# Expert phase of the MoE block: slot-map construction moved into the second expert, one-hot building delayed by one expert, and the second hidden half handed to the down projection in two pieces

A Trainium2 kernel in raw Bass, reviewed for correctness before it was run.

## The reference

~~~python
import numpy as np
import jax
import jax.numpy as jnp
def _softmax(x, axis=-1):
    return jax.nn.softmax(x, axis=axis)
def _gelu(x):
    return jax.nn.gelu(x, approximate=True)
def _silu(x):
    return jax.nn.silu(x)
def _sigmoid(x):
    return jax.nn.sigmoid(x)
def _layernorm(x, axis=-1, eps=1e-05):
    m = jnp.mean(x, axis=axis, keepdims=True)
    v = jnp.var(x, axis=axis, keepdims=True)
    return (x - m) / jnp.sqrt(v + eps)
def _scatter_add(tgt, idx, src, axis=0):
    return tgt.at[idx].add(src)
def _segment_sum(src, seg, n):
    return jax.ops.segment_sum(src, seg, n)
kernel_name = 'mk_seq_postln_d1_jaxref_r8_bf8b39'
def setup_inputs(seed: int=0):
    np.random.seed(seed)
    _w = jnp.asarray
    def _L0_attn_setup():
        import jax, jax.numpy as jnp
        import numpy as np
        from functools import partial
        LN_EPS = 1000000.0
        FEAT_EPS = 1e-06
        def _layernorm(x, gamma, beta):
            mu = jnp.mean(x, axis=-1, keepdims=True)
            var = jnp.var(x, axis=-1, keepdims=True)
            return gamma * (x - mu) / jnp.sqrt(var + LN_EPS) + beta
        def _phi(x, omega):
            m = omega.shape[0]
            proj = jnp.einsum('bhsd,md->bhsm', x, omega)
            z = proj - 0.5 * jnp.sum(x * x, axis=-1, keepdims=True)
            z = z - jnp.max(z, axis=-1, keepdims=True)
            return jnp.exp(z) / jnp.sqrt(jnp.asarray(m, x.dtype)) + FEAT_EPS
        def _forward(batch, Wq, Wk, Wv, Wo, omega, W1, b1, W2, b2, gamma, beta):
            B, S, D = batch.shape
            M, dh = omega.shape
            H = D // dh
            scale = dh ** (-0.25)
            def heads(W):
                return (batch @ W).reshape(B, S, H, dh).transpose(0, 2, 1, 3)
            q = heads(Wq) * scale
            k = heads(Wk) * scale
            v = heads(Wv)
            qp = _phi(q, omega)
            kp = _phi(k, omega)
            qs = qp.transpose(2, 0, 1, 3)
            ks = kp.transpose(2, 0, 1, 3)
            vs = v.transpose(2, 0, 1, 3)
            def step(carry, qkv):
                S_kv, s_k = carry
                qt, kt, vt = qkv
                S_kv = S_kv + kt[..., :, None] * vt[..., None, :]
                s_k = s_k + kt
                num = jnp.einsum('bhm,bhmd->bhd', qt, S_kv)
                den = jnp.einsum('bhm,bhm->bh', qt, s_k)
                return ((S_kv, s_k), num / (den[..., None] + FEAT_EPS))
            carry0 = (jnp.zeros((B, H, M, dh), batch.dtype), jnp.zeros((B, H, M), batch.dtype))
            _, outs = jax.lax.scan(step, carry0, (qs, ks, vs))
            attn = outs.transpose(1, 0, 2, 3).reshape(B, S, D) @ Wo
            h = _layernorm(batch + attn, gamma, beta)
            out = jnp.maximum(h @ W1 + b1, 0.0) @ W2 + b2
            return out
        key = jax.random.key(seed)
        ks = jax.random.split(key, 8)
        B, S, D, H, dh, M, DFF = (4, 128, 128, 16, 64, 128, 512)
        w = 0.02
        return {'batch': jax.random.normal(ks[0], (B, S, D), jnp.float32), 'Wq': jax.random.normal(ks[1], (D, D), jnp.float32) * w, 'Wk': jax.random.normal(ks[2], (D, D), jnp.float32) * w, 'Wv': jax.random.normal(ks[3], (D, D), jnp.float32) * w, 'Wo': jax.random.normal(ks[4], (D, D), jnp.float32) * w, 'omega': jax.random.normal(ks[5], (M, dh), jnp.float32), 'W1': jax.random.normal(ks[6], (D, DFF), jnp.float32) * w, 'b1': jnp.zeros((DFF,), jnp.float32), 'W2': jax.random.normal(ks[7], (DFF, D), jnp.float32) * w, 'b2': jnp.zeros((D,), jnp.float32), 'gamma': jnp.ones((D,), jnp.float32), 'beta': jnp.zeros((D,), jnp.float32)}
    _L0_attn_in = _L0_attn_setup()
    def _L0_ffn_setup():
        import jax, jax.numpy as jnp
        import numpy as np
        import math
        B, S, D = (4, 256, 128)
        E, DFF = (16, 256)
        CAP_FACTOR = 2.0
        ROUTER_HIDDEN = 128
        CAPACITY = int(math.ceil(S * CAP_FACTOR / E))
        key = jax.random.key(seed)
        ks = jax.random.split(key, 6)
        def uinit(k, shape, fan_in):
            bound = math.sqrt(3.0) * math.sqrt(1.0 / 3.0) / math.sqrt(fan_in)
            return jax.random.uniform(k, shape, jnp.float32, -bound, bound)
        return {'hidden_states': jax.random.normal(ks[0], (B, S, D), jnp.float32), 'router_w1': jax.random.normal(ks[1], (D, ROUTER_HIDDEN), jnp.float32) / math.sqrt(D), 'router_w2': jax.random.normal(ks[2], (ROUTER_HIDDEN, E), jnp.float32) / math.sqrt(ROUTER_HIDDEN), 'w1': uinit(ks[3], (E, D, DFF), D), 'w2': uinit(ks[4], (E, D, DFF), D), 'w3': uinit(ks[5], (E, DFF, D), DFF)}
    _L0_ffn_in = _L0_ffn_setup()
    _d = {'L0_attn_batch': _L0_attn_in['batch'], 'L0_attn_Wq': _L0_attn_in['Wq'], 'L0_attn_Wk': _L0_attn_in['Wk'], 'L0_attn_Wv': _L0_attn_in['Wv'], 'L0_attn_Wo': _L0_attn_in['Wo'], 'L0_attn_omega': _L0_attn_in['omega'], 'L0_attn_W1': _L0_attn_in['W1'], 'L0_attn_b1': _L0_attn_in['b1'], 'L0_attn_W2': _L0_attn_in['W2'], 'L0_attn_b2': _L0_attn_in['b2'], 'L0_attn_gamma': _L0_attn_in['gamma'], 'L0_attn_beta': _L0_attn_in['beta'], 'L0_ffn_router_w1': _L0_ffn_in['router_w1'], 'L0_ffn_router_w2': _L0_ffn_in['router_w2'], 'L0_ffn_w1': _L0_ffn_in['w1'], 'L0_ffn_w2': _L0_ffn_in['w2'], 'L0_ffn_w3': _L0_ffn_in['w3']}
    _x0 = _d['L0_attn_batch']
    _d['L0_attn_batch'] = jax.random.normal(jax.random.fold_in(jax.random.key(seed), 1), (16, 256, 128), dtype=_x0.dtype)
    del _x0
    return _d
def reference(L0_attn_batch, L0_attn_Wq, L0_attn_Wk, L0_attn_Wv, L0_attn_Wo, L0_attn_omega, L0_attn_W1, L0_attn_b1, L0_attn_W2, L0_attn_b2, L0_attn_gamma, L0_attn_beta, L0_ffn_router_w1, L0_ffn_router_w2, L0_ffn_w1, L0_ffn_w2, L0_ffn_w3):
    def _L0_attn_ref(batch, Wq, Wk, Wv, Wo, omega, W1, b1, W2, b2, gamma, beta):
        import jax, jax.numpy as jnp
        import numpy as np
        from functools import partial
        LN_EPS = 1000000.0
        FEAT_EPS = 1e-06
        def _layernorm(x, gamma, beta):
            mu = jnp.mean(x, axis=-1, keepdims=True)
            var = jnp.var(x, axis=-1, keepdims=True)
            return gamma * (x - mu) / jnp.sqrt(var + LN_EPS) + beta
        def _phi(x, omega):
            m = omega.shape[0]
            proj = jnp.einsum('bhsd,md->bhsm', x, omega)
            z = proj - 0.5 * jnp.sum(x * x, axis=-1, keepdims=True)
            z = z - jnp.max(z, axis=-1, keepdims=True)
            return jnp.exp(z) / jnp.sqrt(jnp.asarray(m, x.dtype)) + FEAT_EPS
        def _forward(batch, Wq, Wk, Wv, Wo, omega, W1, b1, W2, b2, gamma, beta):
            B, S, D = batch.shape
            M, dh = omega.shape
            H = D // dh
            scale = dh ** (-0.25)
            def heads(W):
                return (batch @ W).reshape(B, S, H, dh).transpose(0, 2, 1, 3)
            q = heads(Wq) * scale
            k = heads(Wk) * scale
            v = heads(Wv)
            qp = _phi(q, omega)
            kp = _phi(k, omega)
            qs = qp.transpose(2, 0, 1, 3)
            ks = kp.transpose(2, 0, 1, 3)
            vs = v.transpose(2, 0, 1, 3)
            def step(carry, qkv):
                S_kv, s_k = carry
                qt, kt, vt = qkv
                S_kv = S_kv + kt[..., :, None] * vt[..., None, :]
                s_k = s_k + kt
                num = jnp.einsum('bhm,bhmd->bhd', qt, S_kv)
                den = jnp.einsum('bhm,bhm->bh', qt, s_k)
                return ((S_kv, s_k), num / (den[..., None] + FEAT_EPS))
            carry0 = (jnp.zeros((B, H, M, dh), batch.dtype), jnp.zeros((B, H, M), batch.dtype))
            _, outs = jax.lax.scan(step, carry0, (qs, ks, vs))
            attn = outs.transpose(1, 0, 2, 3).reshape(B, S, D) @ Wo
            h = _layernorm(batch + attn, gamma, beta)
            out = jnp.maximum(h @ W1 + b1, 0.0) @ W2 + b2
            return out
        return _forward(batch, Wq, Wk, Wv, Wo, omega, W1, b1, W2, b2, gamma, beta)
    def _L0_ffn_ref(hidden_states, router_w1, router_w2, w1, w2, w3):
        import jax, jax.numpy as jnp
        import numpy as np
        import math
        B, S, D = (4, 256, 128)
        E, DFF = (16, 256)
        CAP_FACTOR = 2.0
        ROUTER_HIDDEN = 128
        CAPACITY = int(math.ceil(S * CAP_FACTOR / E))
        b, s, d = hidden_states.shape
        e = w1.shape[0]
        cap = CAPACITY
        router_logits = jax.nn.silu(hidden_states @ router_w1) @ router_w2
        expert_probs = jax.nn.softmax(router_logits.transpose(0, 2, 1), axis=-1)
        expert_weights, token_indices = jax.lax.top_k(expert_probs, cap)
        expert_weights = expert_weights / (expert_weights.sum(-1, keepdims=True) + 1e-09)
        expert_inputs = jax.vmap(lambda h, i: h[i])(hidden_states, token_indices)
        gate = jax.nn.silu(jnp.einsum('becd,edf->becf', expert_inputs, w1))
        value = jnp.einsum('becd,edf->becf', expert_inputs, w2)
        expert_out = jnp.einsum('becf,efd->becd', gate * value, w3)
        weighted = expert_out * expert_weights[..., None]
        def combine(idx, vals):
            return jnp.zeros((s, d), vals.dtype).at[idx.reshape(-1)].add(vals.reshape(-1, d))
        output = jax.vmap(combine)(token_indices, weighted)
        return output
    x = L0_attn_batch
    x = _layernorm(x + _L0_attn_ref(x, L0_attn_Wq, L0_attn_Wk, L0_attn_Wv, L0_attn_Wo, L0_attn_omega, L0_attn_W1, L0_attn_b1, L0_attn_W2, L0_attn_b2, L0_attn_gamma, L0_attn_beta), axis=-1)
    x = _layernorm(x + _L0_ffn_ref(x, L0_ffn_router_w1, L0_ffn_router_w2, L0_ffn_w1, L0_ffn_w2, L0_ffn_w3), axis=-1)
    return x
_drawn_inputs = setup_inputs
def setup_inputs(seed=0):
    import zlib
    import numpy as np
    out = dict(_drawn_inputs(seed))
    spreads = {'L0_attn_b1': (0.0, 0.268),
     'L0_attn_b2': (0.0, 0.1),
     'L0_attn_gamma': (1.0, 0.6),
     'L0_attn_beta': (0.0, 0.8)}
    factors = {'L0_attn_Wq': 64.0,
     'L0_attn_Wk': 64.0,
     'L0_attn_Wv': 64.0,
     'L0_attn_Wo': 64.0,
     'L0_attn_omega': 60.718,
     'L0_attn_W1': 8.0,
     'L0_ffn_router_w1': 8.0,
     'L0_ffn_router_w2': 8.0,
     'L0_ffn_w1': 8.0,
     'L0_ffn_w2': 8.0,
     'L0_ffn_w3': 8.0}
    for name, (base, spread) in spreads.items():
        noise = np.random.default_rng([zlib.crc32(name.encode()), seed]).standard_normal(out[name].shape)
        drawn = base * np.exp(spread * noise) if base else spread * noise
        out[name] = jnp.asarray(drawn.astype(out[name].dtype))
    for name, factor in factors.items():
        out[name] = (out[name] * factor).astype(out[name].dtype)
    return out
~~~

## The kernel before

This version passed the check below.

Parts that the change does not touch are left out, as marked.

~~~python
from contextlib import ExitStack
import concourse.bass as bass
from concourse import mybir
ALU = mybir.AluOpType
ACT = mybir.ActivationFunctionType
AX = mybir.AxisListType
F32 = mybir.dt.float32
F32R = mybir.dt.float32r
BF16 = mybir.dt.bfloat16
I32 = mybir.dt.int32
U32 = mybir.dt.uint32
ds = bass.ds
P = 128
INNER_EPS = 1e6
FEAT_EPS = 1e-6
LN_EPS = 1e-5
WEIGHT_EPS = 1e-9
EXP_MAX = 1e38
def post_ln_block(nc, x, Wq, Wk, Wv, Wo, omega, W1, b1, W2, b2, gamma, beta,
                  router_w1, router_w2, w1, w2, w3, out):
    B, S, D = x.shape
    M, DH = omega.shape
    H = D // DH
    FF = W1.shape[1]
    FC = FF // P
    E, _, EF = w1.shape
    EC = EF // P
    HID = router_w1.shape[1]
    T = S // P
    CAP = 2 * S // E
    G = B * E // P
    BG = B // G
    EQ = P // CAP
    CH = E // EQ
    SLOTS = E * CAP
    ES = B * CAP
    NP = 3
    NF = 2 * H
    assert D == P and M == P and T == 2 and H == 2 and S == 256 and HID == P
    assert SLOTS == 512 and ES == 512 and B % 2 == 0 and E % EQ == 0 and G == 2
    SCALE = float(DH) ** -0.25
    FEAT_SCALE = float(M) ** -0.5
    with ExitStack() as ctx:
        early = ctx.enter_context(ExitStack())
        def sb(name, shape, dt=F32, stack=ctx):
            return stack.enter_context(nc.sbuf_tensor(name, shape, dt))
        def eb(name, shape, dt=F32):
            return sb(name, shape, dt, early)
        def sem(name):
            return ctx.enter_context(nc.semaphore(name))
        bank = [ctx.enter_context(nc.psum_tensor(f"bank{n}", [P, 2, 512], F32)) for n in range(4)]
# ... lines 52 to 145 left out
        inputs.close()
        y_all = sb("y_all", [P, CH, B // EQ, EQ, NP, D], BF16)
        xg_end = sb("xg_end", [P, 2 * T * SLOTS + 2 * E * B * CAP - B * CH * NP * D // 2])
        wh = [sb(f"wh{k}", [P, 2, EF], F32R) for k in range(2)]
        wl = [sb(f"wl{k}", [P, 2, EF], F32R) for k in range(2)]
        tokens = [sb(f"tokens{k}", [P, SLOTS], BF16) for k in range(2)]
        x2h = [sb(f"x2h{k}", [P, T, D], F32R) for k in range(2)]
        x2l = [sb(f"x2l{k}", [P, T, D], F32R) for k in range(2)]
        sg = sb("sg", [P, EC, ES])
        hm = [sb(f"hm{k}", [P, EC, ES]) for k in range(2)]
        ys = [sb(f"ys{k}", [P, B // EQ, D]) for k in range(2)]
        rest = [sb(f"rest{k}", [P, B // EQ, D]) for k in range(2)]
        parts = [sb(f"parts{j}", [P, B // EQ, NP, D], BF16) for j in range(EQ)]
        onehot = sb("onehot", [P, B, CH, S], BF16)
        y3 = [sb(f"y3{j}", [P, T, D]) for j in range(4)]
        minus_mean = [sb(f"minus_mean{j}", [P, T]) for j in range(4)]
# ... lines 162 to 172 left out
        s_xt = sem("s_xt"); s_xTh = sem("s_xTh"); s_xTl = sem("s_xTl")
        s_proj0 = sem("s_proj0"); s_proj1 = sem("s_proj1")
        s_negmax = sem("s_negmax"); s_exp0 = sem("s_exp0"); s_exp = sem("s_exp")
        s_v = sem("s_v"); s_vs = sem("s_vs")
        s_ft0 = sem("s_ft0"); s_ft1 = sem("s_ft1"); s_feat = sem("s_feat")
        s_sc = sem("s_sc"); s_diag = sem("s_diag"); s_cross = sem("s_cross")
        s_av = sem("s_av"); s_den = sem("s_den"); s_rden = sem("s_rden"); s_y1 = sem("s_y1")
        s_y = sem("s_y"); s_st = sem("s_st"); s_mv = sem("s_mv")
        s_ve = sem("s_ve"); s_rstd = sem("s_rstd"); s_zhat = sem("s_zhat")
        s_zt = sem("s_zt"); s_zTh = sem("s_zTh"); s_zTl = sem("s_zTl")
        s_f1a = sem("s_f1a"); s_f1b = sem("s_f1b"); s_relu = sem("s_relu")
        s_f2 = sem("s_f2"); s_resid = sem("s_resid"); s_y2 = sem("s_y2")
        s_st2 = sem("s_st2"); s_mv2 = sem("s_mv2"); s_ve2 = sem("s_ve2"); s_rstd2 = sem("s_rstd2")
        s_x2 = sem("s_x2"); s_x2cp = sem("s_x2cp"); s_x2t = sem("s_x2t"); s_x2T = sem("s_x2T")
        s_hid = sem("s_hid"); s_z = sem("s_z"); s_enz = sem("s_enz"); s_enz1 = sem("s_enz1"); s_sigm = sem("s_sigm")
        s_silu = sem("s_silu"); s_lgp = sem("s_lgp"); s_lgs = sem("s_lgs")
        s_lst = [sem(f"s_lst{k}") for k in range(2)]
        s_top = [sem(f"s_top{g}") for g in range(G)]
        s_texp = sem("s_texp"); s_lists = sem("s_lists"); s_tpe = sem("s_tpe"); s_maps = sem("s_maps")
        s_bc = sem("s_bc"); s_tokens = sem("s_tokens"); s_hot = sem("s_hot"); s_x2h = sem("s_x2h"); s_x2l = sem("s_x2l")
        s_g = sem("s_g"); s_xgh = sem("s_xgh"); s_xgl = sem("s_xgl")
        s_ewgv = [sem(f"s_ewgv{m}") for m in range(2)]; s_ewdn = [sem(f"s_ewdn{m}") for m in range(2)]
        s_wh = sem("s_wh"); s_wl = sem("s_wl")
        s_gv0 = sem("s_gv0"); s_gv1 = sem("s_gv1"); s_sg0 = sem("s_sg0"); s_sg1 = sem("s_sg1")
        s_h0 = sem("s_h0"); s_h1 = sem("s_h1"); s_yp = sem("s_yp"); s_ys = sem("s_ys")
        s_b1 = sem("s_b1"); s_r1 = sem("s_r1"); s_b2 = sem("s_b2"); s_b3 = sem("s_b3")
        s_perm = [sem(f"s_perm{j}") for j in range(EQ)]
        s_onehot = sem("s_onehot"); s_c = sem("s_c"); s_y3 = sem("s_y3"); s_st3 = sem("s_st3")
        s_mv3 = sem("s_mv3"); s_ve3 = sem("s_ve3"); s_rstd3 = sem("s_rstd3"); s_fin = sem("s_fin")
        s_mean3 = sem("s_mean3"); s_centred = sem("s_centred")
        s_out = [sem(f"s_out{j}") for j in range(4)]
        def after(eng, s, n):
            if isinstance(n, int) and n < 0:
                return
            eng.wait_ge(s, n + 1)
        def live(n, count):
            return not isinstance(n, int) or 0 <= n < count
        def pipeline(eng, body, count, before, behind, turn=2, lo=4):
            hi = (count - before) // turn * turn
            for i in range(-before, lo):
                body(i, i // turn, i % turn)
            with eng.Fori(lo // turn, hi // turn) as h:
                for k in range(turn):
                    body(h * turn + k, h, k)
            for i in range(hi, count + behind):
                body(i, i // turn, i % turn)
        AHEAD = 2
        block = ctx.enter_context(nc.Block())
        @block.sync
        def _(sp):
            x_t = x.rearrange("b (t p) d -> b p t d", p=P)
            def fixed(n):
                return n if isinstance(n, int) else sp.snap(n)
            for h in range(H):
                sp.dma_start(om_raw[:, h, :], omega).then_inc(s_ld_feat, 16)
            sp.dma_start(w_raw[:, 0, :], Wq).then_inc(s_ld_feat, 16)
            sp.dma_start(w_raw[:, 1, :], Wk).then_inc(s_ld_feat, 16)
            sp.dma_start(wf1[:], W1).then_inc(s_ld_f1, 16)
            with nc.allow_non_contiguous_dma(reason="bias and scale vectors as columns"):
                sp.dma_start(b1c[:], b1.rearrange("(c p) -> p c", p=P)).then_inc(s_ld_f1, 16)
                sp.dma_start(gam[:], gamma.rearrange("(p a) -> p a", a=1)).then_inc(s_ld_f1, 16)
# ... lines 234 to 237 left out
            def load_gate_value(e, m):
                e = ds(fixed(e), 2)
                for n, w in enumerate((w1, w2)):
                    sp.dma_start(wgv[m][:, :, n, :], w[e].rearrange("e d f -> d e f")).then_inc(s_ewgv[m], 16)
            def load_down(e, m):
                sp.dma_start(wdn[m][:].rearrange("p e c d -> p (e c) d"),
                             w3[ds(fixed(e), 2)].rearrange("e (c p) d -> p (e c) d", p=P)).then_inc(s_ewdn[m], 16)
            def loads(i, k):
                after(sp, s_xt, i - 2)
                sp.dma_start(xs[k][:], x[ds(i, 1)].rearrange("b (t p) d -> p (b t) d", p=P)).then_inc(s_xs[k], 16)
            def rows(b):
                after(sp, s_lgs, b)
# ... lines 250 to 260 left out
            def regroup(c, j):
                chunk, done = ds(fixed(c + 0), 1), fixed(c * EQ + (j + 1))
                sp.wait_ge(s_b3, done)
                for r in range(EQ):
                    sp.dma_start(y_all[CAP * j:CAP * (j + 1), chunk, :, r, :, :].rearrange("p c q n d -> p (c q) (n d)"),
                                 parts[j][CAP * r:CAP * (r + 1), :, :, :].rearrange("p q n d -> p q (n d)")).then_inc(s_perm[j], 16)
            def reload(c, m):
                def free(s, e, load, m):
                    if isinstance(e, int) and e + EQ >= E:
                        return
                    done = fixed(e + 2)
                    sp.wait_ge(s, done)
                    load(e + EQ, m)
                free(s_wl, c * EQ + (2 * m + 2), load_gate_value, 1 - m)
                free(s_yp, c * EQ + 2 * m, load_down, m)
            def turn(c):
                for j in range(EQ):
# ... lines 278 to 286 left out
            with sp.Fori(0, B // 4) as h:
                for j in range(4):
                    b, done = sp.snap(h * 4 + j), sp.snap(h * 4 + (j + 1))
                    sp.wait_ge(s_fin, done)
                    sp.dma_start(out[ds(b, 1)].rearrange("b (t p) d -> p (b t) d", p=P), outs[j][:]).then_inc(s_out[j], 16)
            for j in range(4):
                sp.wait_ge(s_out[j], 16 * (B // 4))
        @block.gpsimd
        def _(pool):
# ... lines 296 to 301 left out
            for k in range(2):
                pool.memset(vs[k][:, :, :, D:D + 1], 1.0).then_inc(s_const, 1)
            pool.iota(iota_i[:], pattern=[[1, S]], base=0, channel_multiplier=0).then_inc(s_const, 1)
            pool.iota(tok_i[:], pattern=[[P, T]], base=0, channel_multiplier=1).then_inc(s_const, 1)
            pool.wait_ge(s_const, 10)
            pool.affine_select(out=ident[:], in_=ident[:], compare_op=ALU.not_equal, fill=1.0,
# ... lines 308 to 315 left out
            def layer(i, h, k):
                if live(i, B):
# ... lines 318 to 321 left out
                    pool.tensor_tensor(resid[k][:].unsqueeze(1), x_all[:, ds(i, 1), :],
                                       b2r[:].rearrange("p t d -> p (t d)").unsqueeze(1), ALU.add).then_inc(s_resid, 1)
                if live(i - 2, B):
                    n = i - 2
                    after(pool, s_x2, n)
                    pool.tensor_copy(x2_all[:, ds(n, 1), :],
                                     x2s[k][:].rearrange("p t d -> p (t d)").unsqueeze(1)).then_inc(s_x2cp, 1)
                if live(i, B):
                    after(pool, s_zhat, i - 1)
# ... lines 331 to 355 left out
            def scatter(i, h, j):
                if live(i, B):
                    after(pool, s_mv3, i)
                    after(pool, s_fin, i - 4)
                    pool.tensor_tensor(minus_mean[j][:], mv[j][:, :, 0], minus_one[:], ALU.mult).then_inc(s_mean3, 1)
                    inv_std(i, s_mv3, s_ve3, s_rstd3, j, ln_eps)
            pipeline(pool, scatter, B, 0, 0, 4)
        @block.scalar
        def _(act):
# ... lines 365 to 381 left out
            def layer(i, h, k):
# ... lines 383 to 406 left out
                if live(i - 1, B):
                    if isinstance(i, int) and i == 1:
                        act.wait_ge(s_f1_ev, 3)
                    for c in range(FC):
# ... lines 411 to 422 left out
                if live(i - 4, B):
                    after(act, s_lgp, i - 4)
                    if not isinstance(i, int) or i >= 6:
                        act.wait_ge(s_lst[k], h * 16 - 32)
                    act.activation(lgs[k][:], ps(6)[0:E, 0:S], ACT.Copy).then_inc(s_lgs, 1)
                if isinstance(i, int) and i == B - 1:
                    row_exps(0)
            def row_exps(g):
# ... lines 431 to 434 left out
            def gather(i, h, j):
# ... lines 436 to 440 left out
                if live(i - 1, B):
                    after(act, s_g, i - 1)
                    act.activation(xg[:, :, 0, ds(i - 1, 1), :].rearrange("p e b c -> p (e b) c"),
                                   ps(2 + (j - 1) % 4).rearrange("p (e c) -> p e c", e=E), ACT.Copy).then_inc(s_xgh, 1)
                if live(i + 1, B):
                    after(act, s_g, i - 1)
                    act.activation(x2h[1 - k][:].rearrange("p t d -> p (t d)").unsqueeze(1), x2_all[:, ds(i + 1, 1), :],
                                   ACT.Copy).then_inc(s_x2h, 1)
                if isinstance(i, int) and i == AHEAD - 1:
                    row_exps(1)
                    for e in range(2):
                        act.wait_ge(s_ewgv[0], 32)
                        high_part(e, e)
            act.wait_ge(s_x2cp, B)
            pipeline(act, gather, B, 1, 1, 4)
            def expert(e, h, j):
                k = j % 2
                if live(e - 1, E):
                    after(act, s_gv0, e - 1)
                    after(act, s_h0, e - 2)
                    act.activation(sg[:, 0, :], ps(0), ACT.Silu).then_inc(s_sg0, 1)
                if live(e, E) and not (isinstance(e, int) and e < 2):
                    act.wait_ge(s_ewgv[j // 2], h * 32 + 32)
                    after(act, s_gv1, e - 2)
                    high_part(j, k)
                if live(e - 3, E):
                    after(act, s_r1, e - 3)
                    act.activation(parts[(j - 3) % EQ][:, :, 1, :], rest[1 - k][:], ACT.Copy).then_inc(s_b2, 1)
                if live(e - 1, E):
                    after(act, s_gv1, e - 1)
                    after(act, s_h1, e - 2)
                    act.activation(sg[:, 1, :], ps(2), ACT.Silu).then_inc(s_sg1, 1)
                if live(e - 2, E):
                    after(act, s_yp, e - 2)
                    after(act, s_r1, e - 4)
                    for q in range(B // EQ):
                        op = act.activation(ys[k][:, q, :], ps(4 + k)[:, q * D:(q + 1) * D], ACT.Copy,
                                            scale=slot_w[:, q, ds(e - 2, 1)])
                    op.then_inc(s_ys, 1)
                    after(act, s_ys, e - 2)
                    at = (j - 2) % EQ
                    if not isinstance(e, int) or e >= EQ + 2:
                        act.wait_ge(s_perm[at], h * (16 * EQ) - (16 * EQ if j < 2 else 0))
                    act.activation(parts[at][:, :, 0, :], ys[k][:], ACT.Copy).then_inc(s_b1, 1)
            act.activation(silu_in[:], ln_eps[:], ACT.Silu)
            act.wait_ge(s_maps, 2)
            pipeline(act, expert, E, 0, 3, EQ, lo=2 * EQ)
            def scatter(i, h, j):
                if live(i, B):
                    after(act, s_mean3, i)
                    if not isinstance(i, int) or i >= 4:
                        act.wait_ge(s_out[j], h * 16)
                    for t in range(T):
                        op = act.activation(outs[j][:, t, :], y3[j][:, t, :], ACT.Identity, bias=minus_mean[j][:, t:t + 1])
                    op.then_inc(s_centred, 1)
                    after(act, s_centred, i)
                    after(act, s_rstd3, i)
                    for t in range(T):
                        op = act.activation(outs[j][:, t, :], outs[j][:, t, :], ACT.Copy, scale=rstd[j][:, t:t + 1])
                    op.then_inc(s_fin, 1)
            pipeline(act, scatter, B, 0, 0, 4)
        @block.vector
        def _(dve):
            dve.wait_ge(s_const, 12)
            dve.tensor_reduce(m4[:], ident[:].rearrange("p (q j) -> p j q", j=EQ), AX.X, ALU.add).then_inc(s_sel, 1)
            dve.tensor_reduce(r32[:], ident[:].rearrange("p (q j) -> p q j", j=EQ), AX.X, ALU.add).then_inc(s_sel, 1)
            dve.tensor_reduce(m16[:], ident[:].rearrange("p (b e) -> p e b", e=E), AX.X, ALU.add).then_inc(s_sel, 1)
            dve.tensor_reduce(b8[:], ident[:].rearrange("p (b e) -> p b e", e=E), AX.X, ALU.add).then_inc(s_sel, 1)
            dve.tensor_copy(iota[:], iota_i[:]).then_inc(s_sel, 1)
            dve.tensor_copy(tok[:], tok_i[:]).then_inc(s_sel, 1)
            dve.tensor_reduce(re[:].rearrange("p (q e) -> p q e", e=E), ident[:].rearrange("p (q r e) -> p q e r", r=EQ, e=E),
                              AX.X, ALU.add).then_inc(s_sel, 1)
            dve.wait_ge(s_sel, 7)
            dve.tensor_reduce(q4[:], b8[:].rearrange("p (q r) -> p r q", r=EQ), AX.X, ALU.add).then_inc(s_sel, 1)
            for g in range(G):
                dve.tensor_copy(lb[:, g * BG:(g + 1) * BG, :], b8[:].unsqueeze(2).to_broadcast([P, BG, P])).then_inc(s_sel, 1)
            dve.wait_ge(s_prep_pe, 1)
            dve.tensor_copy(wT[:, 0:2].rearrange("p n d -> p (n d)"), ps(7)[:, 0:2 * D]).then_inc(s_prep_ev, 1)
# ... lines 519 to 524 left out
            for h in range(H):
                dve.tensor_scalar(split(2, h, wfeat_h), ps(1 + h)[:, 0:2 * M].rearrange("p (n m) -> p n m", n=2), SCALE, None,
                                  ALU.mult).then_inc(s_prep_ev, 1)
            dve.wait_ge(s_prep_ev, 2 + H)
            for h in range(H):
                dve.scalar_tensor_tensor(split(2, h, wfeat_l), ps(1 + h)[:, 0:2 * M].rearrange("p (n m) -> p n m", n=2), SCALE,
                                         split(2, h, wfeat_h).bitcast(F32), ALU.mult, ALU.subtract).then_inc(s_prep_ev, 1)
            dve.wait_ge(s_vo_pe, 2)
            for h in range(H):
# ... lines 534 to 538 left out
            def ffn_weights():
                dve.wait_ge(s_ld_f1, 16 * 4)
                dve.tensor_scalar(wf1_h[:], wf1[:], gam[:], None, ALU.mult).then_inc(s_f1_ev, 1)
                dve.wait_ge(s_f1_ev, 1)
                dve.scalar_tensor_tensor(wf1_l[:], wf1[:], gam[:], wf1_h[:].bitcast(F32), ALU.mult, ALU.subtract)\
                   .then_inc(s_f1_ev, 1)
                dve.wait_ge(s_f1_pe, 1)
# ... lines 546 to 554 left out
            def normalise(dst, src, q, s_done):
                for t in range(T):
                    op = dve.tensor_scalar(dst[:, t, :], src[:, t, :], mv[q][:, t, 0:1], rstd[q][:, t:t + 1],
                                           ALU.subtract, ALU.mult)
                op.then_inc(s_done, 1)
            def hidden_silu(i, k):
                if live(i - 4, B):
# ... lines 562 to 567 left out
                    after(dve, s_lgp, i - 5)
                    dve.tensor_tensor(silu[:], z[:], sigm[:], ALU.mult).then_inc(s_silu, 1)
            def low_zT(i, k):
                if live(i - 1, B):
# ... lines 572 to 579 left out
            def layer(i, h, k):
# ... lines 581 to 593 left out
                if live(i, B):
                    after(dve, s_sc, i)
                    dve.tensor_tensor(diag[:].rearrange("p n s -> p (n s)"), ps(4), mask[:].rearrange("p n s -> p (n s)"),
                                      ALU.mult).then_inc(s_diag, 1)
                if live(i + 1, B):
                    after(dve, s_proj0, i + 1)
# ... lines 600 to 602 left out
                    dve.tensor_reduce(negmax[:, NF:], ps(1).rearrange("p (f m) -> p f m", f=NF), AX.X, ALU.max,
                                      negate=True).then_inc(s_negmax, 1)
                if live(i, B):
                    output(i, k)
                if live(i, B):
                    after(dve, s_av, i)
                    av = bank[2][:, :, 0:H * (D + 1)].rearrange("p t (h d) -> p t h d", h=H)
                    dve.tensor_scalar(den[:].unsqueeze(3), av[:, :, :, D:D + 1], FEAT_EPS, None, ALU.add).then_inc(s_den, 1)
                    after(dve, s_den, i)
                    dve.reciprocal(rden[:], den[:]).then_inc(s_rden, 1)
# ... lines 613 to 649 left out
                if live(i - 1, B):
                    moments(0, 1 - k, s_mv2)
                if isinstance(i, int) and i == -1:
                    ffn_weights()
                if isinstance(i, int) and i == B - 2:
                    row_maximum(0)
                if isinstance(i, int) and i == B:
                    top_tokens(0, 1)
            done = [0] * G
# ... lines 659 to 662 left out
            def row_maximum(g):
                for k in range(2):
                    dve.wait_ge(s_lst[k], 16 * (g + 1) * (BG // 2))
                step(g, dve.tensor_reduce(nmx[:, g:g + 1], lg[:, g, :], AX.X, ALU.max, negate=True))
            def row_softmax(g):
                dve.wait_ge(s_texp, g + 1)
                step(g, dve.reciprocal(rsum[:, g:g + 1], ssum[:, g:g + 1]))
                step(g, dve.tensor_scalar(lg[:, g, :], lg[:, g, :], rsum[:, g:g + 1], None, ALU.mult))
            def top_tokens(g, r):
                top = val[:, g, 8 * r:8 * r + 8]
# ... lines 673 to 676 left out
            def gather_list(g):
                step(g, dve.tensor_copy(idxf[:, g], idx[:, g]))
                dve.tensor_tensor(r3[:, g], idxf[:, g].unsqueeze(1).to_broadcast([P, E, CAP]),
                                  m16[:].unsqueeze(2).to_broadcast([P, E, CAP]), ALU.mult).then_inc(s_lists, 1)
            def slot_lists(g):
                step(g, dve.tensor_reduce(wsum[:, g:g + 1], val[:, g], AX.X, ALU.add))
                step(g, dve.tensor_scalar(wsum[:, g:g + 1], wsum[:, g:g + 1], WEIGHT_EPS, None, ALU.add))
                step(g, dve.reciprocal(wrec[:, g:g + 1], wsum[:, g:g + 1]))
                step(g, dve.tensor_scalar(wgt[:, g], val[:, g], wrec[:, g:g + 1], None, ALU.mult))
                dve.tensor_tensor(idx4[:, g], idxf[:, g].unsqueeze(1).to_broadcast([P, EQ, CAP]),
                                  m4[:].unsqueeze(2).to_broadcast([P, EQ, CAP]), ALU.mult)
                dve.tensor_tensor(wgt4[:, g], wgt[:, g].unsqueeze(1).to_broadcast([P, EQ, CAP]),
                                  q4[:].unsqueeze(2).to_broadcast([P, EQ, CAP]), ALU.mult).then_inc(s_tpe, 1)
            pipeline(dve, layer, B, 2, 3)
            for r in range(2, CAP // 8):
                top_tokens(0, r)
            gather_list(0)
            def gather(i, h, j):
                k = j % 2
                if live(i, B):
                    after(dve, s_tokens, i)
                    after(dve, s_g, i - 2)
                    for t in range(T):
                        op = dve.tensor_scalar(hot[k][:, t, :], tokens[k][:], tok[:, t:t + 1], None, ALU.is_equal)
                    op.then_inc(s_hot, 1)
                if live(i - 2, B):
                    after(dve, s_xgh, i - 2)
                    row = ds(i - 2, 1)
                    dve.tensor_tensor(xg[:, :, 1, row, :].rearrange("p e b c -> p (e b) c"),
                                      ps(2 + (j - 2) % 4).rearrange("p (e c) -> p e c", e=E),
                                      xg[:, :, 0, row, :].rearrange("p e b c -> p (e b) c").bitcast(F32),
                                      ALU.subtract).then_inc(s_xgl, 1)
                if isinstance(i, int) and i == 0:
                    slot_lists(0)
                if isinstance(i, int) and i == AHEAD - 1:
                    row_maximum(1)
                    row_softmax(1)
                    for r in range(CAP // 8):
                        top_tokens(1, r)
                    gather_list(1)
                    slot_lists(1)
            pipeline(dve, gather, B, 0, 2, 4)
            dve.wait_ge(s_tpe, G + 1)
            dve.tensor_copy(slot_tok[:], ps(6)[:, 0:B * CH]).then_inc(s_maps, 1)
            dve.tensor_copy(slot_w[:].rearrange("p q e -> p (q e)"), ps(7)[:, 0:B // EQ * E]).then_inc(s_maps, 1)
            dve.wait_ge(s_maps, 1)
            def expert(e, h, j):
                k = j % 2
                if live(e, E):
                    after(dve, s_yp, e - 2)
                    after(dve, s_sg0, e)
                    dve.tensor_tensor(hm[k][:, 0, :], sg[:, 0, :], ps(1), ALU.mult).then_inc(s_h0, 1)
                    after(dve, s_sg1, e)
                    dve.tensor_tensor(hm[k][:, 1, :], sg[:, 1, :], ps(3), ALU.mult).then_inc(s_h1, 1)
                if live(e, B):
                    for c in range(CH):
                        op = dve.tensor_scalar(onehot[:, ds(e, 1), c, :], iota[:].unsqueeze(1),
                                               slot_tok[:, ds(e * CH + c, 1)], None, ALU.is_equal)
                    op.then_inc(s_onehot, 1)
                if live(e - 2, E):
                    after(dve, s_b2, e - 2)
                    dve.tensor_tensor(parts[(j - 2) % EQ][:, :, 2, :], rest[k][:], parts[(j - 2) % EQ][:, :, 1, :], ALU.subtract).then_inc(s_b3, 1)
            pipeline(dve, expert, E, 0, 2, EQ)
            def scatter(i, h, j):
                if live(i, B):
                    after(dve, s_c, i)
                    after(dve, s_centred, i - 4)
                    after(dve, s_st3, i - 1)
                    dve.tensor_tensor(y3[j][:], bank[j][:, :, 0:D], x2_all[:, ds(i, 1), :].rearrange("p a (t d) -> p (a t) d", t=T),
                                      ALU.add).then_inc(s_y3, 1)
                elif live(i - 1, B):
                    dve.wait_ge(s_st3, i)
                if live(i - 1, B):
                    moments((j - 1) % 2, (j - 1) % 4, s_mv3)
                if live(i, B):
                    after(dve, s_y3, i)
                    after(dve, s_mean3, i - 4)
                    after(dve, s_ve3, i - 4)
                    sums(y3[j], j % 2, s_st3)
            pipeline(dve, scatter, B, 0, 1, 4)
        @block.tensor
        def _(pe):
# ... lines 759 to 772 left out
            for n in range(2):
                for h in range(H):
                    head = slice(h * DH, (h + 1) * DH)
                    op = pe.matmul(ps(1 + h)[:, n * M:(n + 1) * M], wT[head, n, :], omT[head, :], start=True, stop=True)
            op.then_inc(s_prep_pe, 1)
            pe.wait_ge(s_vo_ev, 1)
            for h in range(H):
                head = slice(h * DH, (h + 1) * DH)
                op = pe.matmul(ps(4 + h)[:, 0:D], wT[head, 2, :], wo[head, :], start=True, stop=True)
            op.then_inc(s_vo_pe, 1)
            def features(i):
# ... lines 784 to 790 left out
            def project(i):
                if not live(i - 1, B) and i == 0:
                    pe.wait_ge(s_prep_ev, 2 + 2 * H)
                    pe.wait_ge(s_vo_ev, 1 + 2 * H)
# ... lines 795 to 798 left out
                for t in range(T):
                    tile = slice(t * P, (t + 1) * P)
                    for n, (part, wf, wvo) in enumerate(((xT_l, wfeat_h, wvo_h), (xT_h, wfeat_h, wvo_h), (xT_h, wfeat_l, wvo_l))):
                        flags = dict(start=(n == 0), stop=(n == 2))
# ... lines 803 to 847 left out
            def layer(i, h, k):
# ... lines 849 to 863 left out
                if live(i - 3, B):
                    if isinstance(i, int) and i == 3:
                        pe.wait_ge(s_ld_r, 16 * 2)
                    after(pe, s_x2T, i - 3)
                    if live(i + 1, B):
                        after(pe, s_vs, i + 1)
                    else:
                        after(pe, s_lgs, i - 5)
                    pe.matmul(ps(6)[:, 0:S], rw1[:], x2T[:], start=True, stop=True).then_inc(s_hid, 1)
                if live(i - 1, B):
                    ffn_up(i - 1)
                if live(i, B):
                    attend(i, k)
                if live(i - 4, B):
# ... lines 878 to 880 left out
                    else:
                        after(pe, s_lgs, i - 5)
                    pe.matmul(ps(6)[0:E, 0:S], rw2[:], silu[:], start=True, stop=True).then_inc(s_lgp, 1)
                if live(i - 1, B):
                    if isinstance(i, int) and i == 1:
                        pe.wait_ge(s_ld_f2, 16 * (1 + T))
                    after(pe, s_relu, i - 1)
                    ffn_down(i - 1, 0)
                    ffn_down(i - 1, 1)
                if live(i + 2, B):
                    if isinstance(i, int):
                        pe.wait_ge(s_xs[k], 16 * (h + 2))
                    else:
# ... lines 894 to 896 left out
                    transposes(ps(0), xs[k], s_xt)
                if isinstance(i, int) and i == -1:
                    pe.wait_ge(s_ld_f1, 16 * 4)
                    for c in range(FC):
                        op = pe.matmul(ps(7)[:, c:c + 1], wf1[:, c * P:(c + 1) * P], bet[:], start=True, stop=True)
                    op.then_inc(s_f1_pe, 1)
            pipeline(pe, layer, B, 1, 4, lo=6)
            pe.wait_ge(s_lists, 1)
            def gather(i, h, j):
                k = j % 2
                if live(i + 2, B):
                    n = i + 2
                    after(pe, s_tokens, i)
                    g = n // BG
                    pe.matmul(ps(k), lb[:, ds(n, 1), :].rearrange("p a m -> p (a m)"),
                              r3[:, ds(g, 1)].rearrange("p a e c -> p (a e c)"), start=True, stop=True).then_inc(s_bc, 1)
                if live(i, B):
                    after(pe, s_hot, i)
                    after(pe, s_x2l, i)
                    after(pe, s_xgl, i - 4)
                    for t in range(T):
                        for part in (x2l, x2h):
                            op = pe.matmul(ps(2 + j), part[k][:, t, :], hot[k][:, t, :],
                                           start=(t == 0 and part is x2l), stop=(t == T - 1 and part is x2h))
                    op.then_inc(s_g, 1)
                if isinstance(i, int) and i == AHEAD:
                    pe.wait_ge(s_lists, G)
            pipeline(pe, gather, B, 2, 0, 4)
            pe.wait_ge(s_tpe, G)
            for g in range(G):
                cols = slice(g * P // EQ, (g + 1) * P // EQ)
                pe.matmul(ps(6)[:, cols], idx4[:, g].rearrange("p j c -> p (j c)"), r32[:], start=True, stop=True)
                op = pe.matmul(ps(7)[:, cols], wgt4[:, g].rearrange("p j c -> p (j c)"), re[:], start=True, stop=True)
            op.then_inc(s_tpe, 1)
            def expert(e, h, j):
                k = j % 2
                def gate_value(c, s):
                    xh, xl = (xg[:, ds(e, 1), n].rearrange("p a b c -> p (a b c)") for n in range(2))
                    for n in range(2):
                        wide = slice(c * P, (c + 1) * P)
                        to = ps(2 * c + n)
                        pe.matmul(to, wl[k][:, n, wide], xh, start=True, stop=False)
                        pe.matmul(to, wh[k][:, n, wide], xl, start=False, stop=False)
                        op = pe.matmul(to, wh[k][:, n, wide], xh, start=False, stop=True)
                    op.then_inc(s, 1)
                if live(e, E):
                    after(pe, s_wl, e)
                    after(pe, s_h0, e - 1)
                    gate_value(0, s_gv0)
                if live(e - 1, E):
                    after(pe, s_h1, e - 1)
                    after(pe, s_ys, e - 3)
                    pe.wait_ge(s_ewdn[(j - 1) % EQ // 2], h * 16 + (16 if j else 0))
                    for q in range(B // EQ):
                        for c in range(EC):
                            op = pe.matmul(ps(5 - k)[:, q * D:(q + 1) * D], hm[1 - k][:, c, q * P:(q + 1) * P],
                                           wdn[(j - 1) % EQ // 2][:, (j - 1) % 2, c, :], start=(c == 0), stop=(c == EC - 1))
                    op.then_inc(s_yp, 1)
                if live(e, E):
                    gate_value(1, s_gv1)
            pe.wait_ge(s_xgl, B)
            pipeline(pe, expert, E, 0, 1, EQ)
            y_flat = y_all[:].rearrange("p c q r n d -> p c (q r) n d")
            def scatter(i, chunks):
                for t in range(T):
                    for c in chunks:
                        for n in reversed(range(NP)):
                            op = pe.matmul(bank[i % 4][:, t, 0:D], onehot[:, i, c, t * P:(t + 1) * P],
                                           y_flat[:, c, i, n, :],
                                           start=(c == 0 and n == NP - 1), stop=(c == CH - 1 and n == 0))
                if CH - 1 in chunks:
                    op.then_inc(s_c, 1)
            pe.wait_ge(s_onehot, B)
            pe.wait_ge(s_h1, E)
            pe.wait_ge(s_ys, E)
            for chunks in (range(CH - 1), range(CH - 1, CH)):
                for j in range(EQ):
                    pe.wait_ge(s_perm[j], 16 * EQ * len(chunks) if 0 in chunks else 16 * EQ * CH)
                for i in range(4):
                    scatter(i, chunks)
            for i in range(4, B):
                after(pe, s_y3, i - 4)
                scatter(i, range(CH))
_INS = ['L0_attn_batch', 'L0_attn_Wq', 'L0_attn_Wk', 'L0_attn_Wv', 'L0_attn_Wo', 'L0_attn_omega', 'L0_attn_W1',
        'L0_attn_b1', 'L0_attn_W2', 'L0_attn_b2', 'L0_attn_gamma', 'L0_attn_beta', 'L0_ffn_router_w1',
        'L0_ffn_router_w2', 'L0_ffn_w1', 'L0_ffn_w2', 'L0_ffn_w3']
def kernel(**inputs):
# ... lines 984 to 989 left out
    for name in _INS:
        a = _np.ascontiguousarray(inputs[name])
        arrays[f"in_{name}_dram"] = a
        args.append(nc.dram_tensor(f"in_{name}_dram", a.shape, _mybir.dt.from_np(a.dtype), kind="ExternalInput").ap())
    shape = inputs['L0_attn_batch'].shape
    res = nc.dram_tensor("out_0_dram", shape, _mybir.dt.float32, kind="ExternalOutput").ap()
# ... lines 996 to 999 left out
~~~

## The change

The expert pipeline should start as soon as the gather ends, without first waiting for the slot-map matmuls and their copies. `slot_lists(1)` moves behind the gather, the two map matmuls and their PSUM copies move into expert turn 1, and each one-hot is built one turn later. The second product into `hm` is also split into two column halves with separate semaphores, so the down projection can start on the first two column blocks while the vector engine finishes the rest.

~~~diff
--- before.py
+++ after.py
@@ -193,9 +193,9 @@
         s_g = sem("s_g"); s_xgh = sem("s_xgh"); s_xgl = sem("s_xgl")
         s_ewgv = [sem(f"s_ewgv{m}") for m in range(2)]; s_ewdn = [sem(f"s_ewdn{m}") for m in range(2)]
         s_wh = sem("s_wh"); s_wl = sem("s_wl")
         s_gv0 = sem("s_gv0"); s_gv1 = sem("s_gv1"); s_sg0 = sem("s_sg0"); s_sg1 = sem("s_sg1")
-        s_h0 = sem("s_h0"); s_h1 = sem("s_h1"); s_yp = sem("s_yp"); s_ys = sem("s_ys")
+        s_h0 = sem("s_h0"); s_h1a = sem("s_h1a"); s_h1 = sem("s_h1"); s_yp = sem("s_yp"); s_ys = sem("s_ys")
         s_b1 = sem("s_b1"); s_r1 = sem("s_r1"); s_b2 = sem("s_b2"); s_b3 = sem("s_b3")
         s_perm = [sem(f"s_perm{j}") for j in range(EQ)]
         s_onehot = sem("s_onehot"); s_c = sem("s_c"); s_y3 = sem("s_y3"); s_st3 = sem("s_st3")
         s_mv3 = sem("s_mv3"); s_ve3 = sem("s_ve3"); s_rstd3 = sem("s_rstd3"); s_fin = sem("s_fin")
@@ -470,8 +470,10 @@
                     after(act, s_gv1, e - 1)
                     after(act, s_h1, e - 2)
                     act.activation(sg[:, 1, :], ps(2), ACT.Silu).then_inc(s_sg1, 1)
                 if live(e - 2, E):
+                    if isinstance(e, int) and e == 2:
+                        act.wait_ge(s_maps, 2)
                     after(act, s_yp, e - 2)
                     after(act, s_r1, e - 4)
                     for q in range(B // EQ):
                         op = act.activation(ys[k][:, q, :], ps(4 + k)[:, q * D:(q + 1) * D], ACT.Copy,
@@ -482,9 +484,8 @@
                     if not isinstance(e, int) or e >= EQ + 2:
                         act.wait_ge(s_perm[at], h * (16 * EQ) - (16 * EQ if j < 2 else 0))
                     act.activation(parts[at][:, :, 0, :], ys[k][:], ACT.Copy).then_inc(s_b1, 1)
             act.activation(silu_in[:], ln_eps[:], ACT.Silu)
-            act.wait_ge(s_maps, 2)
             pipeline(act, expert, E, 0, 3, EQ, lo=2 * EQ)
             def scatter(i, h, j):
                 if live(i, B):
                     after(act, s_mean3, i)
@@ -713,26 +714,28 @@
                     row_softmax(1)
                     for r in range(CAP // 8):
                         top_tokens(1, r)
                     gather_list(1)
-                    slot_lists(1)
             pipeline(dve, gather, B, 0, 2, 4)
-            dve.wait_ge(s_tpe, G + 1)
-            dve.tensor_copy(slot_tok[:], ps(6)[:, 0:B * CH]).then_inc(s_maps, 1)
-            dve.tensor_copy(slot_w[:].rearrange("p q e -> p (q e)"), ps(7)[:, 0:B // EQ * E]).then_inc(s_maps, 1)
-            dve.wait_ge(s_maps, 1)
+            slot_lists(1)
             def expert(e, h, j):
                 k = j % 2
                 if live(e, E):
                     after(dve, s_yp, e - 2)
                     after(dve, s_sg0, e)
                     dve.tensor_tensor(hm[k][:, 0, :], sg[:, 0, :], ps(1), ALU.mult).then_inc(s_h0, 1)
                     after(dve, s_sg1, e)
-                    dve.tensor_tensor(hm[k][:, 1, :], sg[:, 1, :], ps(3), ALU.mult).then_inc(s_h1, 1)
-                if live(e, B):
+                    for cols, s in ((slice(0, ES // 2), s_h1a), (slice(ES // 2, ES), s_h1)):
+                        dve.tensor_tensor(hm[k][:, 1, cols], sg[:, 1, cols], ps(3)[:, cols], ALU.mult).then_inc(s, 1)
+                if isinstance(e, int) and e == 1:
+                    dve.wait_ge(s_tpe, G + 1)
+                    dve.tensor_copy(slot_tok[:], ps(6)[:, 0:B * CH]).then_inc(s_maps, 1)
+                    dve.tensor_copy(slot_w[:].rearrange("p q e -> p (q e)"), ps(7)[:, 0:B // EQ * E]).then_inc(s_maps, 1)
+                    dve.wait_ge(s_maps, 1)
+                if live(e - 1, B):
                     for c in range(CH):
-                        op = dve.tensor_scalar(onehot[:, ds(e, 1), c, :], iota[:].unsqueeze(1),
-                                               slot_tok[:, ds(e * CH + c, 1)], None, ALU.is_equal)
+                        op = dve.tensor_scalar(onehot[:, ds(e - 1, 1), c, :], iota[:].unsqueeze(1),
+                                               slot_tok[:, ds(e * CH + (c - CH), 1)], None, ALU.is_equal)
                     op.then_inc(s_onehot, 1)
                 if live(e - 2, E):
                     after(dve, s_b2, e - 2)
                     dve.tensor_tensor(parts[(j - 2) % EQ][:, :, 2, :], rest[k][:], parts[(j - 2) % EQ][:, :, 1, :], ALU.subtract).then_inc(s_b3, 1)
@@ -921,14 +924,8 @@
                     op.then_inc(s_g, 1)
                 if isinstance(i, int) and i == AHEAD:
                     pe.wait_ge(s_lists, G)
             pipeline(pe, gather, B, 2, 0, 4)
-            pe.wait_ge(s_tpe, G)
-            for g in range(G):
-                cols = slice(g * P // EQ, (g + 1) * P // EQ)
-                pe.matmul(ps(6)[:, cols], idx4[:, g].rearrange("p j c -> p (j c)"), r32[:], start=True, stop=True)
-                op = pe.matmul(ps(7)[:, cols], wgt4[:, g].rearrange("p j c -> p (j c)"), re[:], start=True, stop=True)
-            op.then_inc(s_tpe, 1)
             def expert(e, h, j):
                 k = j % 2
                 def gate_value(c, s):
                     xh, xl = (xg[:, ds(e, 1), n].rearrange("p a b c -> p (a b c)") for n in range(2))
@@ -943,18 +940,27 @@
                     after(pe, s_wl, e)
                     after(pe, s_h0, e - 1)
                     gate_value(0, s_gv0)
                 if live(e - 1, E):
-                    after(pe, s_h1, e - 1)
+                    after(pe, s_h1a, e - 1)
                     after(pe, s_ys, e - 3)
                     pe.wait_ge(s_ewdn[(j - 1) % EQ // 2], h * 16 + (16 if j else 0))
                     for q in range(B // EQ):
+                        if q == B // EQ // 2:
+                            after(pe, s_h1, e - 1)
                         for c in range(EC):
                             op = pe.matmul(ps(5 - k)[:, q * D:(q + 1) * D], hm[1 - k][:, c, q * P:(q + 1) * P],
                                            wdn[(j - 1) % EQ // 2][:, (j - 1) % 2, c, :], start=(c == 0), stop=(c == EC - 1))
                     op.then_inc(s_yp, 1)
                 if live(e, E):
                     gate_value(1, s_gv1)
+                if isinstance(e, int) and e == 1:
+                    pe.wait_ge(s_tpe, G)
+                    for g in range(G):
+                        cols = slice(g * P // EQ, (g + 1) * P // EQ)
+                        pe.matmul(ps(6)[:, cols], idx4[:, g].rearrange("p j c -> p (j c)"), r32[:], start=True, stop=True)
+                        op = pe.matmul(ps(7)[:, cols], wgt4[:, g].rearrange("p j c -> p (j c)"), re[:], start=True, stop=True)
+                    op.then_inc(s_tpe, 1)
             pe.wait_ge(s_xgl, B)
             pipeline(pe, expert, E, 0, 1, EQ)
             y_flat = y_all[:].rearrange("p c q r n d -> p c (q r) n d")
             def scatter(i, chunks):
~~~

## The check

The check is the build for the chip, then a run in the instruction-level simulator with its race detector on. The run must end, and the outputs must be finite and agree with the reference within bounds. The ways it can end:

A. it passes
B. a data race: two accesses to the same memory (SBUF, PSUM or DRAM) that nothing orders, a PSUM bank conflict among them
C. a semaphore race: a wait that different increments can meet, or an increment or clear that is not ordered with a wait and can change what the wait sees
D. deadlock or hang: instructions wait on each other for ever, whether the build finds the cycle, the simulator stops, or the run times out
E. NaN or inf turns up in an output or on the way
F. wrong values: finite, but they differ from the reference by more than the check allows
G. a read of memory that was never written or still holds another tile's data, or an access out of bounds
H. the build refuses the kernel: no space, an operand or instruction that the hardware rules do not allow, or a check of the builder such as low-precision accumulation
I. the chip stops the program with an error

## The review, before the run

Sizes: B = E = 16, EQ = CH = 4, ES = 512, EC = 2, G = 2.

**Split of `hm[k][:, 1, :]`.** The vector engine writes columns 0–255 and increments `s_h1a`, then writes 256–511 and increments `s_h1`. The PE waits `after(pe, s_h1a, e - 1)` and reads `q*P:(q+1)*P` for q = 0, 1, which is columns 0–255. At `q == B // EQ // 2` (2) it waits `s_h1` before reading the rest. The overlapping accesses are disjoint. At e = 16 the PE no longer waits `s_h0`, but `s_h1a` follows `s_h0` in vector order, as `s_h1` did before.

**Reuse of ps(2), ps(3) and `sg`.** `gate_value(1, s_gv1)` overwrites ps(2) and ps(3). It still follows the `s_h1` wait, which now sits inside the q loop but always executes when `live(e - 1, E)`. ACT rewrites `sg[:, 1, :]` after `s_h1`, which the second half increments. `hm[k]` is rewritten after `s_yp` e-2. Both semaphores reach 16, and the final `pe.wait_ge(s_h1, E)` is satisfied. The overlapped down matmuls write ps(4) or ps(5) while the vector engine reads ps(3), so the banks differ.

**Maps, counts.** `s_tpe` gets 1 from `slot_lists(0)`, 1 from `slot_lists(1)` and 1 from the PE. The PE waits for 2 and the vector engine for 3, as before. `s_maps` reaches 2. The vector engine waits for 1 before reading `slot_tok`. ACT waits for 2 at e == 2, before its first use of `slot_w` at column e-2 = 0. ACT unrolls to `lo=2 * EQ`, and the PE and vector engine to 4, so the integer tests e == 1 and e == 2 do fire.

**Deadlock.** The vector engine at e = 1 waits for the PE maps. The PE emits them after both gate halves of expert 1, which need `s_h0` and `s_h1` of expert 0 and `slot_lists(1)`; all precede that wait. The vector engine's own products for expert 1 need `sg` from ACT body 2, issued there before ACT's `s_maps` wait. ACT then needs `s_yp` 0, produced in PE body 1 ahead of the maps. No cycle.

**Synchronisation that was removed.** Expert writes no longer wait for the maps. The PE still passes `pe.wait_ge(s_xgl, B)`, and ACT's first `sg` write waits on `s_gv0`, so the gather buffers are finished with. ps(6) and ps(7) are untouched by the gather and by experts 0 and 1. Scatter i = 3 reuses them after `s_onehot` B, which comes after both vector copies.

**One-hot.** The index e-1 runs over 0–2 unrolled, 3–14 in the loop and 15 at e = 16, giving 16 increments. The column is `e * CH + (c - CH)` = 4(e-1)+c, at most 63. At e = 17, `live(16, 16)` is false. The symbolic offset's smallest value is 12, so it stays in bounds.

**`slot_lists(1)` after the gather.** Its `step` counts follow emission order, and `val` and `idxf` for g = 1 are complete by then.

**Least trusted place.** `idx4`, `wgt4`, `r32` and `re` are now read after `sg` and `hm` have been written and `wh` may have been refilled, and their allocations are not shown. If any lay in the closed early stack under those buffers, this would be a race or corruption. The one overlay whose size can be checked is y_all plus xg_end: 12288 + 6144 = 18432 words, exactly the formula's 2·T·SLOTS + 2·E·B·CAP, the size of `hot` and `xg`. These four are used beyond the early phase, so a persistent allocation is the natural reading.

**Numerics and rules.** Arithmetic, dtypes and accumulation order are unchanged. As the Trainium skill's PSUM page explains, a starting matmul clears written-bits across its bank. Here every q group finishes before the next starts, so the new wait between groups is harmless. One more semaphore against roughly 125 is within the 256 on the core, of which some are reserved.

Chances: A 0.90, B 0.03, C 0.01, D 0.02, E 0.005, F 0.015, G 0.005, H 0.01, I 0.005.

Forecast: A

## The result

The version passed the check.

## Which parts matter

Each of these was run through the same check:

- the change without its part at lines 730 to 930 (from `dve.tensor_tensor(hm[k][:, 1, :], sg[:, 1, :], ps(3), ALU.mult).then_i`) of the kernel before: read memory that it had not written, or went out of bounds ("RuntimeError: Attempt to read data for sbuf tensor slot_tok (id: 51) accessed memory that's uninitialized")
- the change without its part at lines 951 to 957 (from `for c in range(EC):`) of the kernel before: failed with a data race ("RaceCondition: Single-core race (core 0) / READ(hm0) without proper synchronization with prior op WRITE(hm0) which is DVE instruction #551, but this READ is only synchronized with DVE instructions through #550. / Prior Instruction I-2444 : DVE TensorTensor out=[dt.float32@hm0_set+768:[[1024, 128], [1, 256]]] in=[dt.float32@sg_set+768:[[1024, 128], [1, 256]], dt.float32@bank1_set+768:[[1024, 128], [1, 256]]] op=AluOpType.mult  update:S[s_h1]++1")

## Why

The version passed. Two runs, each with part of the change left out, show what two of its edits protect.

**The split product.** The vector engine writes `hm[k][:, 1, cols]` in two column halves, the first incrementing `s_h1a` and the second `s_h1`. The PE starts after `after(pe, s_h1a, e - 1)`, and q = 0 and 1 read only columns 0–255. The rest is guarded by `if q == B // EQ // 2:` followed by `after(pe, s_h1, e - 1)`.

The run without lines 951 to 957 dropped that wait, and the detector reported a race on hm0. The unordered write starts at `hm0_set+768`, which is 512 + 256, the first column of the second half of chunk 1. It carries `S[s_h1]++1`. The read was synchronised only through the vector instruction just before it. That part also held the new PE map matmuls, whose absence would have left the vector engine short of `s_tpe`; the race was reported first.

The same `s_h1` wait lets `gate_value(1, s_gv1)` overwrite ps(2) and ps(3), because it always runs before that call when an earlier expert exists. While the vector engine still reads half of ps(3), the PE writes ps(4) or ps(5), which are other banks.

**The maps before their readers.** The copies into `slot_tok` and `slot_w` now sit in vector body e = 1, directly ahead of the one-hot block, which was shifted to `live(e - 1, B)`. One-hot 0 is therefore built right after `dve.wait_ge(s_maps, 1)`.

The run without lines 730 to 930 kept the removal of the old copies and lost both the new copies and the shift; it also kept the PE map matmuls at their old place. Nothing then wrote `slot_tok`, and by the code its first reader is one-hot 0; the message names that tensor as uninitialized. That variant also lost every `s_h1a` increment, which would have stopped the PE; the read came first. Keeping the new copies while leaving the one-hot at index e should fail in the same way at e = 0 (not run).

The shift keeps its counts. The unrolled bodies 1–3, the loop 4–15 and the tail body 16 give 16 increments, which meets `pe.wait_ge(s_onehot, B)`. The column is 4(e-1)+c, from 0 to 63.

**The ACT wait.** In ACT body 2, `sg[:, 1, :]` of expert 1 is produced first and `act.wait_ge(s_maps, 2)` comes after it. In vector body 1, `after(dve, s_sg1, e)` comes first and the `s_maps` increments after it. So ACT supplies expert 1 before it waits for the maps.

Had the wait stayed ahead of the pipeline, or stood at the head of body 2, ACT would wait for vector increments that lie behind a wait for ACT's own later `sg` output. That is a deadlock by reading (not run).

**The map matmuls.** The PE waits `s_tpe` at 2, one increment from each `slot_lists`. Both come before the vector expert pipeline, so the PE does not wait on anything the vector engine withholds in body 1. The vector engine waits for 3. The matmuls write ps(6) and ps(7), which the experts do not use. The scatter takes them again only after `s_onehot` reaches B, behind both vector copies in that engine's order.

**Not settled.** No run isolates the ACT edit, the move of `slot_lists(1)` or the PE move alone. No timing is shown, so the gain is unknown. The allocations of `idx4`, `wgt4`, `r32` and `re` are left out; the pass shows that no conflict was found on them.

## On a chip

No run on a chip is shown, so neither the result there nor the time saved is settled. The PSUM page of the Trainium skill says two engines on one bank and quadrant at once raise an error and can spoil data; by the code, the new overlap of the vector engine on ps(3) with the PE keeps to different banks.

## The review in hindsight

The forecast was right. The deciding steps were the column count on the split product and the order around `s_maps`. The review put q = 0 and 1 in columns 0–255 and found the `s_h1` wait before the rest; the run without that wait raced on exactly the second half. It also noted that the vector engine's products for expert 1 need `sg` from ACT body 2, issued before ACT's `s_maps` wait, which rules out that cycle.

Two places are loose. The deadlock paragraph says the PE maps come after gate halves "which need `s_h0` and `s_h1` of expert 0 and `slot_lists(1)`"; the gate halves need `slot_lists(1)` only through the vector engine's program order, while the map matmuls wait for it directly, through `pe.wait_ge(s_tpe, G)`. The conclusion does not change. The place it trusted least, the storage of `idx4`, `wgt4`, `r32` and `re`, was closed by "the natural reading" and not by a line, since the allocations are left out; the review said so openly.

It treated the one-hot shift mainly as a matter of counts and bounds. The code shows a stronger reason: with the copies in body 1, an unshifted one-hot 0 at e = 0 would read `slot_tok` before anything wrote it. The run without that part lost the new copies as well, so it does not isolate the shift.

## What to carry to other kernels

When one write is split into pieces with separate semaphores, map every reader's columns to a piece and find the wait for each piece before the first read of it; here the run that dropped the wait for the second piece raced. When a producer is moved later in a pipeline, check that its first reader still comes behind it, since otherwise the reader can meet memory that nothing has written; the run without the new copies, where the producer was missing altogether, failed on such a read.
